# A change to a kernel

A Trainium2 kernel in raw Bass. Each change is traced through the code before it is run; then its result is given, and at the end why.

## The inputs

The reference program's inputs, by name, type and shape:

~~~text
L0_attn_a_x: float32 [4, 1024, 128]
L0_attn_a_Wqkv: float32 [384, 128]
L0_attn_a_bqkv: float32 [384]
L0_attn_a_Wo: float32 [128, 128]
L0_attn_a_bo: float32 [128]
L0_attn_b_W_in: float32 [2, 512, 128]
L0_attn_b_conv_w: float32 [2, 256, 4]
L0_attn_b_conv_b: float32 [2, 256]
L0_attn_b_W_x: float32 [2, 40, 256]
L0_attn_b_W_dt: float32 [2, 256, 8]
L0_attn_b_b_dt: float32 [2, 256]
L0_attn_b_A_log: float32 [2, 256, 16]
L0_attn_b_D: float32 [2, 256]
L0_attn_b_W_out: float32 [2, 128, 256]
L0_ffn_gate_weight: float32 [8, 128]
L0_ffn_shared_gate_up: float32 [1876, 128]
L0_ffn_shared_down: float32 [128, 938]
L0_ffn_experts_gate_up: float32 [8, 1876, 128]
L0_ffn_experts_down: float32 [8, 128, 938]
~~~

## The kernel

This version passes the check below. Parts that the changes do not touch are left out, as marked.

~~~python
from collections import namedtuple
from contextlib import ExitStack
import concourse.bass as bass
from concourse import mybir
import numpy as np
F32 = mybir.dt.float32
BF16 = mybir.dt.bfloat16
I32 = mybir.dt.int32
U32 = mybir.dt.uint32
ALU = mybir.AluOpType
ACT = mybir.ActivationFunctionType
AX = mybir.AxisListType
ds = bass.ds
P = 128
B, T, D = 4, 1024, 128
NT = B * T // P
TPB = T // P
EPS = 1e-5
H, HD = 16, 8
# ... lines 20 to 27 left out
E, I = 8, 938
NC = -(-I // P)
FULL = (NC - 1) * P
ITAIL = I - FULL
TAIL_AT = 64
TAIL = TAIL_AT + ITAIL
GU = 2 * FULL + TAIL
EXPERT = GU + NC * D
CA = 4
LODGERS = 8
SLOTS = 2 * NT + E - 1
UNROLL = 4
QUARTERS = 4
BATCH = 4
# ... lines 42 to 49 left out
STREAMS = 2
XR = 2 * NS + RANK
SEG = 512
PAD = 4
WIDE = PAD + T
DECAYS = 8
Ahead = namedtuple("Ahead", "cols gated hT bank s_first s_up s_gate s_h s_turn s_cols")
def wait(eng, sem, value):
    if isinstance(value, int) and value <= 0:
        return
    eng.wait_ge(sem, value)
def hybrid_block_kernel(nc, a, out):
    ctx = ExitStack()
    with ctx:
        def sb(name, shape, dt=F32, scope=ctx):
            return scope.enter_context(nc.sbuf_tensor(name, shape, dt))
        def sem(name, scope=ctx):
            return scope.enter_context(nc.semaphore(name))
        X = sb("X", [P, NT * D])
        ident = sb("ident", [P, P])
        experts = sb("experts", [P, (E + 1) * EXPERT])
# ... lines 71 to 77 left out
        before = sb("before", [P, P])
# ... lines 79 to 96 left out
        def load_expert(sp, n, done):
            sp.dma_start(experts[:, n * EXPERT:(n + 1) * EXPERT], a["experts"][:, n * EXPERT:(n + 1) * EXPERT]).then_inc(done, 16)
# ... lines 99 to 132 left out
        def row_sums(dve, t):
            dve.bn_stats(row_stats[:, ds(t, 1), :], X[:, ds(t * D, D)]).then_inc(row_summed, 1)
        def whole(x):
            return x
        def variances(dve, s_stats, s_var, of=whole, nth=1, done=None):
# ... lines 138 to 149 left out
        def inverses(dve, s_std, s_rstd, nth=1, of=whole):
            dve.wait_ge(s_std, nth)
            dve.reciprocal(of(rstd[:]), of(rstd[:])).then_inc(s_rstd, 1)
            dve.wait_ge(s_rstd, nth)
        def deviations(act, s_var, s_std, nth=1, of=whole):
            act.wait_ge(s_var, nth)
            act.activation(of(rstd[:]), of(rstd[:]), ACT.Sqrt).then_inc(s_std, 1)
# ... lines 157 to 159 left out
            def own(ins):
                done[0] += 1
                ins.then_inc(s_step, 1)
                pool.wait_ge(s_step, done[0])
# ... lines 164 to 189 left out
        first_up_ps = edge.enter_context(nc.psum_tensor("first_up_ps", [P, 4, SEG], F32))
# ... lines 191 to 201 left out
        def ahead_up(pe, made, c, k):
            at = GU_AT + (k * (NC - 1) + c) * P
            pe.matmul(made.bank(c, k), experts[:, at:at + P], made.cols, start=True, stop=True).then_inc((made.s_first, made.s_up)[k], 1)
        def ahead_gate(act, made, c):
            act.wait_ge(made.s_first, c + 1)
            wait(act, made.s_h, c - 1)
            act.activation(made.gated.rearrange("p (k t) -> p k t", k=2)[:, c % 2, :], made.bank(c, 0), ACT.Silu).then_inc(made.s_gate, 1)
        def ahead_product(dve, made, c):
            dve.wait_ge(made.s_gate, c + 1)
            dve.wait_ge(made.s_up, c + 1)
            dve.tensor_tensor(made.hT[:, c % 2, 0:SEG], made.gated.rearrange("p (k t) -> p k t", k=2)[:, c % 2, :], made.bank(c, 1), ALU.mult).then_inc(made.s_h, 1)
        def attention():
            scope = ExitStack()
            with scope:
                def tb(name, shape, dt=F32):
                    return sb(name, shape, dt, scope)
                def ts(name):
                    spent.append(sem("at_" + name, scope))
                    return spent[-1]
# ... lines 221 to 246 left out
                y_ps = scope.enter_context(nc.psum_tensor("y_ps", [P, H // 2, P], F32))
# ... lines 248 to 257 left out
                s_inv, s_y, s_y_turned = ts("inv"), ts("y"), ts("y_turned")
# ... lines 259 to 274 left out
                def inverses(act, nth, of):
                    act.wait_ge(s_var, nth)
                    act.activation(of(rstd[:]), of(rstd[:]), ACT.Ln).then_inc(s_log, 1)
                    act.wait_ge(s_log, nth)
                    act.activation(of(rstd[:]), of(rstd[:]), ACT.Exp, scale=-0.5).then_inc(s_inverse, 1)
# ... lines 280 to 294 left out
                with nc.Block() as block:
# ... lines 296 to 305 left out
                    def _(pool):
# ... lines 307 to 313 left out
                        def body(n, r):
# ... lines 315 to 321 left out
                            if alive(n, r + 5):
# ... lines 323 to 330 left out
                                pool.tensor_tensor(x, X[:, ds(j * D, D)], mean[:, ds(j, 1)].to_broadcast([P, D]), ALU.subtract).then_inc(s_centred, 1)
                                pool.wait_ge(s_centred, t + 1)
                                pool.tensor_tensor(x, x, rstd[:, ds(j, 1)].to_broadcast([P, D]), ALU.mult).then_inc(s_ln, 1)
# ... lines 334 to 351 left out
                        def tail():
# ... lines 353 to 355 left out
                    def _(act):
# ... lines 357 to 419 left out
                        def tail():
# ... lines 421 to 432 left out
                    def _(dve):
# ... lines 434 to 465 left out
                        def pick(t, ps):
                            dve.wait_ge(s_pv, t + 1)
                            wait(dve, s_y, NW * t)
                            dve.reciprocal(inv[:].rearrange("p (h o) -> p h o", o=2), ps[:, :, PAIR - 2:PAIR]).then_inc(s_inv, 1)
                            dve.wait_ge(s_inv, t + 1)
                            for w in range(NW):
                                q = slice(32 * w, 32 * w + 32)
                                dve.tensor_tensor(y[q, :].rearrange("p (h o e) -> p h o e", o=2, e=HD),
                                                  ps[q, :, 2 * HD * w:2 * HD * (w + 1)].rearrange("p h (o e) -> p h o e", o=2),
                                                  inv[q, :].rearrange("p (h o) -> p h o", o=2).unsqueeze(3).to_broadcast([32, H // 2, 2, HD]), ALU.mult).then_inc(s_y, 1)
# ... lines 476 to 497 left out
                        def tail():
# ... lines 499 to 518 left out
                    def _(pe):
# ... lines 520 to 531 left out
                        def scores(n, r):
# ... lines 533 to 538 left out
                            pe.wait_ge(s_spread, t + 1 if isinstance(t, int) else spread_count)
                            wait(pe, s_mask, t if isinstance(t, int) else mask_count)
# ... lines 541 to 545 left out
                        def body(n, r):
                            if alive(n, r + 1) and not (isinstance(n, int) and at(n, r + 1) == 0):
                                scores(n, r + 1)
                            if alive(n, r - 2):
                                t = at(n, r - 2)
                                pe.wait_ge(s_yT, t + 1)
                                pe.matmul(summed_in(y_ps), yT[:], woT[:], start=True, stop=True).then_inc(s_wo, 1)
# ... lines 553 to 587 left out
                            if isinstance(n, int) and at(n, r) == NEXT - 1:
# ... lines 589 to 600 left out
                            if alive(n, r - 1):
                                t = at(n, r - 1)
                                if not isinstance(t, int):
                                    pe.reg_mov(y_count, NW * t + NW)
                                pe.wait_ge(small_in, SMALL)
                                pe.wait_ge(s_y, NW * t + NW if isinstance(t, int) else y_count)
                                pe.transpose(turned_in(y_ps), y[:], ident[:]).then_inc(s_y_turned, 1)
# ... lines 608 to 614 left out
                        def turn_y(t, ps):
                            pe.wait_ge(s_y, NW * t + NW)
# ... lines 617 to 625 left out
                        def tail():
                            scores(TPB - 1, B - 1)
                            add_up(NEXT - 2, y_ps)
                            pe.wait_ge(s_x, NEXT - 1)
                            products_of(NEXT - 1, y_ps)
# ... lines 631 to 633 left out
                            turn_y(NEXT - 1, y_ps)
                            pe.wait_ge(s_mask, NT)
                            products_of(NEXT, other_y_ps)
                            add_up(NEXT - 1, y_ps)
# ... lines 638 to 642 left out
                            products_of(LAST, y_ps)
# ... lines 644 to 649 left out
                            turn_y(LAST, y_ps)
                            pe.wait_ge(made.s_h, 1)
                            ahead_up(pe, made, 2, 0)
                            add_up(LAST, y_ps)
                            ahead_up(pe, made, 2, 1)
                        run(pe.Fori, body, tail)
        def ffn(n):
            scope = ExitStack()
            with scope:
                def tb(name, shape, dt=F32):
                    return sb(f"f{n}_" + name, shape, dt, scope)
                def ts(name):
                    made = sem(f"f{n}_" + name, scope)
                    if n == 0:
                        spent_ffn.append(made)
                    return made
                def pb(name, shape):
                    return inner.enter_context(nc.psum_tensor(f"f{n}_" + name, shape, F32))
# ... lines 668 to 670 left out
                weights_space = tb("weights", [P, 2 * GU])
# ... lines 672 to 678 left out
                marked = [one_hot(2 * SLOTS) for k in range(2)]
                in_tile = [one_hot(SLOTS) for k in range(2)]
                inner = ExitStack()
                with inner:
# ... lines 683 to 689 left out
                    many = tb("many", [P, max(E * NT, SLOTS * E)])
# ... lines 691 to 704 left out
                    holder = tb("holder", [P, SLOTS])
                    found = tb("found", [P, SLOTS])
                    source = tb("source", [P, SLOTS], I32)
                    home_row = tb("home_row", [P, SLOTS], I32)
                    take = tb("take", [P, 2], I32)
                    expert_f = tb("expert_f", [P, SLOTS])
                    weights_at = tb("weights_at", [P, SLOTS // UNROLL + 1, UNROLL], I32)
                    xin, xT = (shared_space[:, at:at + 2 * D].rearrange("p (k d) -> p k d", k=2) for at in (SEG, SEG + 2 * D)) if n else (tb(x, [P, 2, D]) for x in ("xin", "xT"))
                    back_to = tb("back_to", [P, 2], I32)
                    made = ahead_of[n]
                    gated, hT = made.gated, made.hT
                    out_cols = shared_space[:, 0:SEG] if n else tb("out_cols", [P, SEG])
                    yout = passing[:, SEG:SEG + 2 * D].rearrange("p (k d) -> p k d", k=2) if n else tb("yout", [P, 2, D])
                    up_ps = ps[:, 2:6, :] if n else first_up_ps
                    ta_ps, tb_ps, xt_ps, y_ps = (ps[:, k, :] for k in (0, 1, 6, 7)) if n else (pb(x, [P, SEG]) for x in ("ta_ps", "tb_ps", "xt_ps", "y_ps"))
                    GATE_A, UP_A, GATE_B, UP_B = (up_ps[:, k, :] for k in range(4))
# ... lines 721 to 726 stand in the diff
                    s_r, s_shift, s_rexp, s_taken, s_count, s_route = (ts(x) for x in ("r", "shift", "rexp", "taken", "count", "route"))
                    s_written, s_hot, s_inverted, s_take = ts("written"), ts("hot"), ts("inverted"), ts("take")
                    s_xin, s_tx, s_xT2 = [ts("xin0"), ts("xin1")], ts("tx"), ts("xT")
                    s_upA, s_upB, s_gA, s_gB, s_gZ, s_hA, s_hB = (ts(x) for x in ("upA", "upB", "gA", "gB", "gZ", "hA", "hB"))
                    s_weights, s_down, s_y = (ts(x) for x in ("weights", "down", "y"))
                    s_upS, s_gS, s_hS = made.s_up, made.s_gate, made.s_h
# ... lines 733 to 738 stand in the diff
                    gates = gated[:].rearrange("p (k t) -> p k t", k=2)
                    acts = [hT[:, 0, 0:SEG], hT[:, 1, 0:SEG]]
                    late_cols = scratch
                    DOWN_AT = E * EXPERT + GU
                    LAG = AHEAD
                    def lagging(beside):
                        def after(g, c):
                            k = g * NC + c - LAG
                            if k >= 0:
                                beside(*divmod(k, NC))
# ... lines 749 to 751 left out
                    def columns_of(t, many):
                        return made.cols[:, t * P:(t + many) * P] if t < GROUP else cols[:, t * P:(t + many) * P]
                    def chunk_rows(c):
                        return slice(0, P) if c < NC - 1 else HIGH
                    def shared(chunk, end, groups, after=lambda g, c: None):
                        for k, g in enumerate(groups):
                            for c in range(NC):
# ... lines 759 to 761 left out
                    if n == 0:
                        s_pre, s_pads, s_first_stats, s_first_shift, s_first_ln, s_first_turn = (
                            ts(x) for x in ("pre", "pads", "first_stats", "first_shift", "first_ln", "first_turn"))
                        first_numbers = tb("first_numbers", [P, SHIFT + 1, GROUP])
                        s_first_cols, s_taps, s_first_conv = ts("first_cols"), ts("taps"), ts("first_conv")
                        FIRST_WEIGHTS = 16 * (1 + len(first_weights))
                    EARLY_GROUPS, LATE_GROUPS = range(GROUPS - LATE), range(GROUPS - LATE, GROUPS)
                    def run(fori, body, before=lambda m: None):
                        def turn(m):
                            before(m)
                            for i in range(UNROLL):
                                body(m * UNROLL + i, i % 2, i)
                        turn(0)
                        with fori(1, SLOTS // UNROLL) as m:
                            turn(m)
# ... lines 777 to 782 stand in the diff
                            count = [0]
                            def own(ins):
                                count[0] += 1
                                ins.then_inc(s_r, 1)
                                dve.wait_ge(s_r, count[0])
# ... lines 788 to 837 left out
                            def find_bases():
                                counted = many[:, 0:E * NT].rearrange("p (e t) -> p e t", e=E)
# ... lines 840 to 860 left out
                            def find_experts():
                                ended = many[:, 0:SLOTS * E].rearrange("p (t e) -> p t e", e=E)
                                own(dve.tensor_tensor(ended, ends[:].unsqueeze(1).to_broadcast([P, SLOTS, E]),
                                                      tile_number[:].unsqueeze(2).to_broadcast([P, SLOTS, E]), ALU.is_le))
                                own(dve.tensor_reduce(expert_f[:], ended, AX.X, ALU.add))
                            def place_weights():
                                own(dve.tensor_scalar(expert_f[:], expert_f[:], float(E - 1), None, ALU.min))
                                own(dve.tensor_scalar(expert_f[:], expert_f[:], float(EXPERT), None, ALU.mult))
                                full = SLOTS // UNROLL
                                by_turn = expert_f[:, 0:full * UNROLL].rearrange("p (m i) -> p m i", i=UNROLL)
                                dve.tensor_copy(weights_at[:, 0:full, :], by_turn)
                                dve.tensor_copy(weights_at[:, full, 0:SLOTS % UNROLL], expert_f[:, full * UNROLL:SLOTS]).then_inc(s_route, 1)
                            def mark(b):
                                of = slice(b * BATCH, (b + 1) * BATCH)
                                spread_out = lambda x, width: x[:, of].unsqueeze(2).to_broadcast([P, BATCH, width])
                                wait(dve, s_inverted, b - 1)
                                dve.tensor_tensor(lanes[b % 2], spread_out(lane_of[:], P), lane[:].unsqueeze(1).to_broadcast([P, BATCH, P]), ALU.is_equal)
                                own(dve.tensor_tensor(in_tile[b % 2], spread_out(tile_of[:], SLOTS), tile_number[:].unsqueeze(1).to_broadcast([P, BATCH, SLOTS]), ALU.is_equal))
                                for k in range(2):
                                    ins = dve.tensor_tensor(marked[b % 2][:, :, k * SLOTS:(k + 1) * SLOTS], in_tile[b % 2], spread_out(marks[:, k, :], SLOTS), ALU.mult)
                                ins.then_inc(s_hot, 1)
                            def find_holders():
                                dve.wait_ge(s_inverted, BATCHES)
                                own(dve.tensor_scalar(holder[:], tb_ps[:, 0:SLOTS], float(MARK), None, ALU.mult))
                                own(dve.tensor_tensor(holder[:], holder[:], tb_ps[:, SLOTS:2 * SLOTS], ALU.add))
                                own(dve.tensor_scalar(found[:], holder[:], 1.0, spill[:, 0:1], ALU.is_lt, ALU.mult))
                                own(dve.scalar_tensor_tensor(found[:], holder[:], -1.0, found[:], ALU.add, ALU.add))
                                own(dve.tensor_copy(home_row[:], found[:]))
# ... lines 889 to 896 left out
                            assert len(router) == NC + MARK_AFTER
                            def chunk(g, c, follows):
                                if made_ahead(g, c):
                                    return
                                k = g * NC + c
                                w = chunk_rows(c)
                                up_half = up_ps[w, 2 * (c % 2) + (1 if c < NC - 1 else 0), :]
# ... lines 904 to 908 left out
                            def end(g):
                                dve.wait_ge(s_tS, g + 1)
                                dve.tensor_tensor(X[:, ds(g * SEG, SEG)], X[:, ds(g * SEG, SEG)], ta_ps[:], ALU.add).then_inc(s_xS, 1)
                            def beside(g, c):
                                if g == 0:
                                    if c + 2 < GROUPS:
                                        normalise_rows(c + 2)
                                    elif c == NC - 1:
                                        shift()
                                else:
                                    k = (g - 1) * NC + c
                                    b = k - len(router)
                                    if b < 0:
                                        router[k]()
                                    elif b < BATCHES:
                                        mark(b)
                                    elif b == BATCHES:
# ... lines 926 to 932 stand in the diff
                                if exists(t):
                                    dve.wait_ge(s_gA, t + 1)
                                    dve.tensor_tensor(hT[:, s, A], gated[:, A], UP_A, ALU.mult).then_inc(s_hA, 1)
                                    if exists(t + 3):
                                        dve.wait_ge(s_xin[1 - s], (t + s) * 8 + 16)
                                        dve.tensor_copy(take[:, 1 - s:2 - s], source[:, ds(t + 3, 1)]).then_inc(s_take, 1)
                                    if isinstance(t, int) and t == 0:
                                        end(EARLY_GROUPS[-1])
# ... lines 941 to 953 stand in the diff
                            def combine(first, stop):
                                final = []
                                for j, g, w in SHARES[first:stop]:
                                    if n == 0 and g is G1 and j < NT - GROUP:
                                        final.append(j)
# ... lines 959 to 968 left out
                            def beside_late(g, c):
                                k = (g - LATE_GROUPS[0]) * NC + c - COMBINE_AFTER
                                if 0 <= k * COMBINED < len(SHARES):
                                    combine(k * COMBINED, (k + 1) * COMBINED)
                                if (g, c) == (LATE_GROUPS[-1], NC - 1):
# ... lines 974 to 981 left out
                        def _(act):
                            def copy_columns(g):
                                act.wait_ge(s_turn, g + 1)
                                act.activation(cols[:, g * SEG:(g + 1) * SEG], (ta_ps, tb_ps)[g % 2][:], ACT.Copy).then_inc(s_cols, 1)
# ... lines 986 to 992 left out
                            def chunk(g, c, follows):
                                if made_ahead(g, c):
                                    return
                                k = g * NC + c
                                act.wait_ge(s_upS, k + 1)
                                wait(act, s_hS, k - 1)
                                act.activation(gates[chunk_rows(c), c % 2, :], up_ps[0:P if c < NC - 1 else ITAIL, 2 * (c % 2), :], ACT.Silu).then_inc(s_gS, 1)
                                if follows and c == 0:
                                    copy_out(g - 1)
                            def copy_out(g):
                                act.wait_ge(s_dS, g * NC + NC)
                                wait(act, s_tS, g)
                                act.activation(out_cols[:], y_ps[:], ACT.Copy).then_inc(s_yS, 1)
# ... lines 1006 to 1015 left out
                            def body(t, s, i):
                                if exists(t):
                                    wait(act, s_hA, t)
                                    act.wait_ge(s_upA, t + 1)
                                    act.activation(gated[:, A], GATE_A, ACT.Silu).then_inc(s_gA, 1)
                                    if exists(t + 1):
                                        next_columns(t + 1, 1 - s)
                                    wait(act, s_hB, t)
                                    act.wait_ge(s_upB, t + 1)
                                    act.activation(gated[:, B_], GATE_B[:, 0:WB], ACT.Silu).then_inc(s_gB, 1)
                                    act.activation(gated[HIGH, Z], GATE_Z, ACT.Silu).then_inc(s_gZ, 1)
                                    if isinstance(t, int) and t == 1:
                                        keep_late()
                            run(act.Fori, body)
                            def beside_late(g, c):
# ... lines 1031 to 1036 left out
                                if n == 0 and (g, c) == (LATE_GROUPS[1], 3):
                                    act.wait_ge(s_first_turn, 1)
                                    act.activation(scan_xT[:, 0, PAD:PAD + SEG], tb_ps[:], ACT.Copy).then_inc(s_first_cols, 1)
                            def first_silu(h):
                                act.wait_ge(s_first_conv, h + 1)
                                act.activation(first_u[:, h, :], (tb_ps, xt_ps)[h][:], ACT.Silu, bias=conv_b[:, h:h + 1])
# ... lines 1043 to 1051 left out
                        def _(pe):
                            pe.wait_ge(experts_in, EXPERTS_IN)
                            def turn(g):
                                wait(pe, s_cols, g - 1)
                                pe.wait_ge(s_ln, 1 if g == 1 else g + 1)
                                for i in range(GROUP):
                                    mm = pe.transpose((ta_ps, tb_ps)[g % 2][:, i * P:(i + 1) * P], rows[:, g * GROUP + i, :], ident[:])
# ... lines 1059 to 1065 left out
                            def invert(b):
                                pe.wait_ge(s_hot, b + 1)
                                for k in range(BATCH):
                                    mm = pe.matmul(tb_ps[:, 0:2 * SLOTS], lanes[b % 2][:, k, :], marked[b % 2][:, k, :], start=(b == 0 and k == 0), stop=(b == BATCHES - 1 and k == BATCH - 1), skip_group_check=True)
                                mm.then_inc(s_inverted, 1)
                            def beside(g, c):
# ... lines 1072 to 1075 left out
                                elif (g, c) != (1, COUNT_AFTER):
                                    b = (g - 2) * NC + c - 1 - MARK_AFTER
# ... lines 1078 to 1083 left out
                            def chunk(g, c, follows):
                                k = g * NC + c
                                tokens = late_cols[:, (g - LATE_GROUPS[0]) * SEG:(g - LATE_GROUPS[0] + 1) * SEG] if g in LATE_GROUPS else columns_of(g * GROUP, GROUP)
                                if made_ahead(g, c):
                                    if c:
                                        down(g, c - 1)
                                    return
                                wait(pe, s_hS, k - 1)
                                if c < NC - 1:
                                    for bank, at in ((0, c * P), (1, (NC - 1 + c) * P)):
                                        mm = pe.matmul(up_ps[:, 2 * (c % 2) + bank, :], experts[:, GU_AT + at:GU_AT + at + P], tokens, start=True, stop=True)
                                else:
                                    mm = pe.matmul(up_ps[0:TAIL, 2 * (c % 2), :], experts[:, DOWN_AT - TAIL:DOWN_AT], tokens, start=True, stop=True)
                                mm.then_inc(s_upS, 1)
                                if c:
                                    down(g, c - 1)
                                elif follows:
                                    down(g - 1, NC - 1)
                                if follows and c == 1:
                                    turn_out(g - 1)
                            def down(g, c):
# ... lines 1105 to 1107 left out
                                pe.wait_ge(s_hS, g * NC + (c + 1))
                                pe.matmul(y_ps[:], experts[w, DOWN_AT + c * D:DOWN_AT + (c + 1) * D], acts[c % 2][w], start=(c == 0), stop=(c == NC - 1), skip_group_check=True).then_inc(s_dS, 1)
# ... lines 1110 to 1117 left out
                            def end(g):
                                down(g, NC - 1)
                                turn_out(g)
                            def columns(where, rows, at, width):
                                return experts[0:rows, where + at:where + at + width] if isinstance(where, int) else experts[0:rows, ds(where + at, width)]
                            def up(t, s, chunks):
                                for c in chunks:
                                    bank, col = (0, c * P) if c < CA else (2, (c - CA) * P)
                                    for k, at in ((0, c * P), (1, FULL + c * P)):
                                        mm = pe.matmul(up_ps[:, bank + k, col:col + P], weights[:, s, at:at + P], xT[:, s, :], start=True, stop=True)
                                return mm
                            def up_tail(s):
                                return pe.matmul(up_ps[0:TAIL, 2, WZ], weights[:, s, 2 * FULL:GU], xT[:, s, :], start=True, stop=True)
                            where = {}
                            tile_before = pe.alloc_register(f"f{n}_tile_before")
                            turn_now = [0]
                            def keep_place(m):
                                turn_now[0] = m
                                if not isinstance(m, int) or m > 0:
                                    where[-1] = nc.tensor.snap(tile_before, min_val=0, max_val=(E - 1) * EXPERT)
                            def find(m, first):
                                found_tiles = UNROLL if not isinstance(m, int) or m < SLOTS // UNROLL else SLOTS % UNROLL
                                _, found = nc.values_load_multi_w_load_instructions(weights_at[0:1, ds(m, 1), first:min(first + 2, found_tiles)], engines=[mybir.EngineType.PE], min_val=0, max_val=(E - 1) * EXPERT)
                                where.update(enumerate(found, first))
# ... lines 1142 to 1144 left out
                            def end_early(g):
# ... lines 1146 to 1149 left out
                                down(g, NC - 1)
                            def body(t, s, i):
                                if exists(t):
# ... lines 1153 to 1156 left out
                                    if isinstance(t, int) and t == 0:
                                        turn_out(EARLY_GROUPS[-1])
                                    if exists(t + 1):
                                        turn_in(t + 1, 1 - s)
                                    wait(pe, s_hB, t)
# ... lines 1162 to 1174 stand in the diff
                                    pe.reg_mov(tile_before, where[i])
                            pe.wait_ge(s_cols, 1)
                            shared(chunk, end_early, EARLY_GROUPS, lagging(beside))
                            run(pe.Fori, body, keep_place)
                            pe.wait_ge(s_late, 1)
                            pe.wait_ge(s_y, SLOTS)
                            def beside_late(g, c):
                                if n == 0 and (g, c) == (LATE_GROUPS[1], 2):
                                    pe.wait_ge(s_first_ln, 1)
                                    for t in range(GROUP):
                                        mm = pe.transpose(tb_ps[:, t * P:(t + 1) * P], xn[:, t * P:(t + 1) * P], ident[:])
                                    mm.then_inc(s_first_turn, 1)
                            def convolve_first(h, taps):
                                for k in taps:
                                    at = PAD - TAPS + 1 + k
                                    mm = pe.matmul((tb_ps, xt_ps)[h][:], conv_w[:, 0, k, h * P:(h + 1) * P], scan_xT[:, 0, at:at + SEG], start=(k == 0), stop=(k == TAPS - 1))
                                if taps[-1] == TAPS - 1:
                                    mm.then_inc(s_first_conv, 1)
                            def end_late(g):
# ... lines 1194 to 1197 left out
                                down(g, NC - 1)
# ... lines 1199 to 1205 left out
                        def _(sp):
# ... lines 1207 to 1216 left out
                            for q in range(2):
                                sp.wait_ge(s_home[q], (SLOTS + 1 - q) // 2 * 16)
# ... lines 1219 to 1240 left out
                        def _(pool):
                            result, stored = (pool.alloc_register(f"f{n}_{x}") for x in ("result", "stored"))
                            pool.reg_mov(result, 0)
                            def home(k, s):
                                pool.reg_add(result, result, 1)
                                if not isinstance(k, int):
                                    pool.reg_mov(stored, (k + s) * 8)
                                pool.wait_ge(s_route, 1)
                                pool.wait_ge(s_y, result)
                                wait(pool, s_home[1 - s], (k + s) * 8 if isinstance(k, int) else stored)
                                pool.indirect_dma_start(expert_out[n], bass.IndirectOffsetOnAxis(ap=back_to[:, s:s + 1].bitcast(U32), axis=0),
                                                        yout[:, s, :], None).then_inc(s_home[s], 16)
                            gathered, freed = (pool.alloc_register(f"f{n}_{x}") for x in ("gathered", "freed"))
                            pool.reg_mov(gathered, 0)
                            def gather(t, s):
                                pool.reg_add(gathered, gathered, 1)
                                if not isinstance(t, int):
# ... lines 1258 to 1260 left out
                                wait(pool, s_tx, t - 1 if isinstance(t, int) else freed)
                                pool.indirect_dma_start(xin[:, s, :], None, tokens_out[n], bass.IndirectOffsetOnAxis(ap=take[:, s:s + 1].bitcast(U32), axis=0)).then_inc(s_xin[s], 16)
                            gather(0, 0)
                            gather(1, 1)
                            pool.wait_ge(s_inverted, BATCHES)
                            if n:
# ... lines 1267 to 1290 stand in the diff
                                pool.tensor_tensor(conv_w[:, 0], conv_w[:, 0], in_wT[:, 0:DI].unsqueeze(1).to_broadcast([P, TAPS, DI]), ALU.mult).then_inc(s_pads, 1)
                                pool.memset(scan_xT[:, :, 0:PAD], 0.0).then_inc(s_pads, 1)
                                group_statistics(pool, first_numbers, s_first_stats, s_first_shift, summed[0] + GROUP)
                                pool.wait_ge(s_taps, 16)
        def mamba():
            scope = ExitStack()
            with scope:
                def tb(name, shape, dt=F32):
                    return sb("m_" + name, shape, dt, scope)
                def ts(name):
                    return sem("m_" + name, scope)
# ... lines 1302 to 1319 left out
                hT = tb("hT", [P, STREAMS, WIDE])[:]
# ... lines 1321 to 1338 left out
                s_w, s_skipped, s_zero, s_halves, s_first_dt = ts("w"), ts("skipped"), ts("zeroed"), ts("halves"), ts("first_dt")
                s_stats, s_var, s_std, s_rstd = ts("stats"), ts("var"), ts("std"), ts("rstd")
                s_exp_A, s_neg_A = ts("exp_A"), ts("neg_A")
                s_ln, s_added = ts("ln"), ts("added")
                s_side0, s_side1, s_read0, s_read1 = ts("side0"), ts("side1"), ts("read0"), ts("read1")
                s_silu, s_rows, s_bc, s_rounded, s_less, s_parts = (ts(x) for x in ("silu", "rows", "bc", "rounded", "less", "parts"))
                s_soft, s_dt, s_dtu = ts("soft"), ts("dt"), ts("dtu")
                s_rows_out, s_b_rep, s_away, s_last, s_steps, s_shift = (ts(x) for x in ("rows_out", "b_rep", "away", "last", "steps", "shift"))
                s_c = [ts(f"c{r}") for r in range(C_RING)]
                s_b, s_drive, s_decay, s_state, s_seen, s_acc = ts("b"), ts("drive"), ts("decay"), ts("state"), ts("seen"), ts("acc")
                s_turned, s_back, s_y = ts("turned"), ts("back"), ts("y")
                s_scaled, s_upright, s_hT = ts("scaled"), ts("upright"), ts("hT")
                s_group, s_group_shift, s_group_ln = ts("group"), ts("group_shift"), ts("group_ln")
# ... lines 1352 to 1356 left out
                UNITS = lower[:LEAD] + [x for pair in zip(upper, lower[LEAD:]) for x in pair] + upper[len(lower) - LEAD:]
# ... lines 1358 to 1362 left out
                def columns_in(U, k):
                    l, s, t = UNITS[U]
                    at = PAD + t % C * SEG - HIST + k
                    return (xT if l == 0 else hT)[:, s, at:at + SEG]
# ... lines 1367 to 1400 left out
                with nc.Block() as block:
# ... lines 1402 to 1423 left out
                    def _(pe):
# ... lines 1425 to 1451 left out
                        def rows_of(V):
# ... lines 1453 to 1457 left out
                            if V >= 2:
                                pe.wait_ge(s_y, V - 1)
# ... lines 1460 to 1462 left out
                        def subtract(V, k):
                            pe.wait_ge(s_rounded, V * 2 + k + 1)
                            pe.matmul(SIDE1[0:32], minus[32 * k:32 * k + 32, :], parts[32 * k:32 * k + 32, V % 2, :], start=False, stop=True, skip_group_check=True).then_inc(s_less, 1)
# ... lines 1466 to 1544 left out
                        def project_out(W):
                            l = UNITS[W][0]
                            pe.wait_ge(s_y, W + 1)
# ... lines 1548 to 1555 left out
                        def turn_group():
                            pe.wait_ge(s_group_ln, 1)
                            pe.wait_ge(s_y, N_UNITS - 1)
# ... lines 1559 to 1637 left out
                    def _(act):
# ... lines 1639 to 1693 left out
                        def gated(V, h):
# ... lines 1695 to 1732 left out
                        def projected(W):
                            l, s, t = UNITS[W]
                            if l < NL - 1:
                                at = PAD + t % C * SEG
                                act.wait_ge(s_side0, nth0["out", W] + 1)
                                act.activation(hT[:, s, at:at + SEG], SIDE0, ACT.Copy).then_inc(s_read0, 1)
# ... lines 1739 to 1852 left out
                    def _(pool):
                        pool.memset(hT[:, :, 0:PAD], 0.0).then_inc(s_hT, 1)
# ... lines 1855 to 1893 left out
                    def _(dve):
# ... lines 1895 to 1927 left out
                        def gate_y(W):
                            dve.wait_ge(s_back, W + 1)
                            dve.wait_ge(s_silu, W + 1)
                            dve.tensor_tensor(y, z(W), SIDES, ALU.mult).then_inc(s_y, 1)
# ... lines 1932 to 1986 left out
        ps = second_edge.enter_context(nc.psum_tensor("ps", [P, 8, SEG], F32))
# ... lines 1988 to 1991 left out
        ahead_of.append(Ahead(passing[:, 0:SEG], shared_space[:, NC * P:2 * NC * P], shared_space[:, 2 * NC * P:4 * NC * P].rearrange("p (k f) -> p k f", k=2),
# ... lines 1993 to 1998 left out
def lay_out(v):
# ... lines 2000 to 2005 left out
    o["woT"] = c(f("L0_attn_a_Wo").T)
    o["bo"] = c(f("L0_attn_a_bo").reshape(1, D))
    gate_up = np.concatenate([f("L0_ffn_experts_gate_up"), f("L0_ffn_shared_gate_up")[None]]).transpose(0, 2, 1)
    gate, up = np.split(gate_up, 2, 2)
    space = np.zeros((E + 1, D, TAIL_AT - ITAIL), np.float32)
# ... lines 2011 to 2017 stand in the diff
    w_in = f("L0_attn_b_W_in")
    o["m_inT"] = c(w_in[:, :DI].transpose(2, 0, 1).reshape(D, NL * DI))
    o["m_gateT"] = c(w_in[:, DI:].transpose(2, 0, 1).reshape(D, NL * DI))
    o["m_taps"] = c(f("L0_attn_b_conv_w").reshape(NL, DI, TAPS).transpose(0, 2, 1).reshape(1, -1))
    o["m_conv_b"] = chan(f("L0_attn_b_conv_b"))
# ... lines 2023 to 2036 left out
    o["tile_number"] = np.tile(np.arange(SLOTS, dtype=np.float32), (P, 1))
# ... lines 2038 to 2044 left out
    seen = (k > q) & (k <= q + 32)
    first = seen & ((p[:, None] >= 32) | (k >= 32))
    o["mask"] = c(np.where(np.stack([seen, first], 1), 0, MASKED).astype(np.float32).reshape(P, -1))
# ... lines 2048 to 2058 left out
~~~

## The check

Each version is built for the chip and then run in the instruction-level simulator with its race detector on. The run must end, and the outputs must be finite and agree with the reference within bounds. A version can fail by a data race, a semaphore race, a deadlock, NaN or inf, wrong values, a read of memory that it has not written, or a refusal by the build. The simulator fills memory that was never written with NaN and refuses most reads of bytes that still belong to an earlier tile.

## Change 1, to the kernel above

~~~diff
--- before.py
+++ after.py
@@ -721,6 +721,8 @@
                     A, B_, Z = slice(0, CA * P), slice(CA * P, FULL), slice(FULL, NC * P)
                     WB, WZ = FULL - CA * P, slice(FULL - CA * P, FULL - CA * P + P)
                     GATE_Z, LOW, HIGH = up_ps[0:ITAIL, 2, WZ], slice(0, ITAIL), slice(TAIL_AT, TAIL)
+                    result_ps, tail_rows = (y_ps[:, 0:D], tb_ps[:, 0:D]), (HIGH, LOW)
+                    down_tails = many[:, 0:2 * D].rearrange("p (k d) -> p k d", k=2)
                     s_stats, s_var, s_std, s_rstd = ts("stats"), ts("var"), ts("std"), ts("rstd")
                     s_ln, s_logit = ts("ln"), ts("logit")
                     s_turn, s_cols = made.s_turn, made.s_cols
@@ -733,6 +735,7 @@
                     s_dS = ts("dS")
                     s_yS, s_tS, s_xS, s_late, s_sum = (ts(x) for x in ("yS", "tS", "xS", "late", "sum"))
                     s_home, s_g = [ts("home0"), ts("home1")], [ts(f"g{c}") for c in range(QUARTERS)]
+                    s_tails = ts("tails")
                     GROUPS = NT // GROUP
                     COUNT_AFTER, MARK_AFTER = 5, 6
                     BATCHES = 2 * NT // BATCH
@@ -777,6 +780,10 @@
                         turn(SLOTS // UNROLL)
                     def exists(t):
                         return not isinstance(t, int) or 0 <= t < SLOTS
+                    def finished(t, s):
+                        if isinstance(t, int) and t == SLOTS:
+                            return [(t - 1, 1 - s)]
+                        return [(k, side) for side, k in ((0, t - 2), (1, t - 1)) if exists(k)] if s == 0 else []
                     with nc.Block() as block:
                         @block.vector
                         def _(dve):
@@ -926,7 +933,6 @@
                                         find_holders()
                             shared(chunk, lambda g: None, EARLY_GROUPS, lagging(beside))
                             dve.wait_ge(s_dS, len(EARLY_GROUPS) * NC)
-                            own(dve.memset(hT[:, :, Z], 0.0))
                             dve.wait_ge(s_xin[0], 16)
                             dve.tensor_copy(take[:, 0:1], source[:, 2:3]).then_inc(s_take, 1)
                             def body(t, s, i):
@@ -941,13 +947,12 @@
                                     dve.wait_ge(s_gB, t + 1)
                                     dve.tensor_tensor(hT[:, s, B_], gated[:, B_], UP_B[:, 0:WB], ALU.mult)
                                     dve.wait_ge(s_gZ, t + 1)
-                                    dve.tensor_tensor(hT[HIGH, s, Z], gated[HIGH, Z], up_ps[HIGH, 2, WZ], ALU.mult).then_inc(s_hB, 1)
-                                if exists(t - 1):
-                                    k = t - 1
-                                    wait(dve, s_home[1 - s], (k - (1 - s)) * 8)
-                                    dve.tensor_copy(back_to[:, 1 - s:2 - s], home_row[:, ds(k, 1)])
-                                    dve.wait_ge(s_down, t)
-                                    dve.tensor_copy(yout[:, 1 - s, :], y_ps[:, 0:D]).then_inc(s_y, 1)
+                                    dve.tensor_tensor(hT[tail_rows[s], i // 2, Z], gated[HIGH, Z], up_ps[HIGH, 2, WZ], ALU.mult).then_inc(s_hB, 1)
+                                for k, side in finished(t, s):
+                                    wait(dve, s_home[side], (k - side) * 8)
+                                    dve.tensor_copy(back_to[:, side:side + 1], home_row[:, ds(k, 1)])
+                                    dve.wait_ge(s_down, k + 1)
+                                    dve.tensor_copy(yout[:, side, :], result_ps[side]).then_inc(s_y, 1)
                             run(dve.Fori, body)
                             SHARES = [(j, g, w) for c in range(QUARTERS) for g, w in ((G0, w0), (G1, w1)) for j in range(c * NT // QUARTERS, (c + 1) * NT // QUARTERS)]
                             unsummed = []
@@ -1162,13 +1167,16 @@
                                     up(t, s, range(CA, NC - 1))
                                     up_tail(s).then_inc(s_upB, 1)
                                 if exists(t - 1):
-                                    wait(pe, s_y, t - 1)
+                                    wait(pe, s_y, t - 2)
                                     pe.wait_ge(s_hA, t)
                                     pe.wait_ge(s_hB, t)
-                                    for c in range(NC):
+                                    for c in range(NC - 1):
                                         rhs = columns(where[i - 1], P, GU + c * D, D)
-                                        mm = pe.matmul(y_ps[:, 0:D], hT[:, 1 - s, c * P:(c + 1) * P], rhs, start=(c == 0), stop=(c == NC - 1))
-                                    mm.then_inc(s_down, 1)
+                                        pe.matmul(result_ps[1 - s], hT[:, 1 - s, c * P:(c + 1) * P], rhs, start=(c == 0), stop=False, skip_group_check=True)
+                                for k, side in finished(t, s):
+                                    w, pair = tail_rows[side], (i - 1) % UNROLL // 2
+                                    pe.wait_ge(s_tails, k + 1)
+                                    pe.matmul(result_ps[side], hT[w, pair, Z], down_tails[w, pair, :], start=False, stop=True, skip_group_check=True).then_inc(s_down, 1)
                                 if i % 2 == 0 and exists(t):
                                     find(turn_now[0], i)
                                 if i == UNROLL - 1 and exists(t):
@@ -1267,24 +1275,26 @@
                                 pool.wait_ge(lodgers_in, 16 * LODGERS)
                             else:
                                 pool.wait_ge(experts_in, EXPERTS_IN)
-                            def fetch(t, s, where):
+                            def fetch(t, s, pair, where):
                                 wait(pool, s_upB, t - 1)
                                 pool.tensor_copy(weights[:, s, :], experts[:, ds(where, GU)]).then_inc(s_weights, 1)
+                                wait(pool, s_down, t - 3)
+                                pool.tensor_copy(down_tails[tail_rows[s], pair, :], experts[tail_rows[s], ds(where + GU + FULL, D)]).then_inc(s_tails, 1)
                             def turn(m):
                                 found_tiles = UNROLL if not isinstance(m, int) or m < SLOTS // UNROLL else SLOTS % UNROLL
                                 _, found = nc.values_load_multi_w_load_instructions(weights_at[0:1, ds(m, 1), 0:found_tiles], engines=[mybir.EngineType.Pool], min_val=0, max_val=(E - 1) * EXPERT)
                                 for i, where in enumerate(found):
                                     t = m * UNROLL + i
-                                    fetch(t, i % 2, where)
+                                    fetch(t, i % 2, i // 2, where)
                                     if exists(t + 2):
                                         gather(t + 2, i % 2)
-                                    if not isinstance(t, int) or t >= 2:
-                                        home(t - 2, i % 2)
+                                    if not isinstance(t, int) or t >= 3:
+                                        home(t - 3, (i + 1) % 2)
                             turn(0)
                             with pool.Fori(1, SLOTS // UNROLL) as m:
                                 turn(m)
                             turn(SLOTS // UNROLL)
-                            for t in range(SLOTS - 2, SLOTS):
+                            for t in range(SLOTS - 3, SLOTS):
                                 home(t, t % 2)
                             if n == 0:
                                 pool.wait_ge(s_pre, FIRST_WEIGHTS)
@@ -2011,7 +2021,7 @@
     down = np.concatenate([f("L0_ffn_experts_down"), f("L0_ffn_shared_down")[None]]).transpose(0, 2, 1)
     full = down[:, :FULL].reshape(E + 1, NC - 1, P, D).transpose(0, 2, 1, 3).reshape(E + 1, P, FULL)
     tail = np.zeros((E + 1, P, D), np.float32)
-    tail[:, TAIL_AT:TAIL] = down[:, FULL:]
+    tail[:, :ITAIL] = tail[:, TAIL_AT:TAIL] = down[:, FULL:]
     o["experts"] = c(np.concatenate([gate[..., :FULL], up[..., :FULL], gate[..., FULL:], space, up[..., FULL:], full, tail], 2).transpose(1, 0, 2).reshape(P, -1))
     o["gateT"] = c(f("L0_ffn_gate_weight").T)
     chan = lambda x: c(x.reshape(NL, HALF, P, -1).transpose(2, 0, 1, 3).reshape(P, -1))
~~~

### Trace

1. Hunks, in order.
   - Names: `result_ps` (first 128 columns of `y_ps` and `tb_ps`), `tail_rows = (HIGH, LOW)`, and `down_tails`, a view of `many[:, 0:256]`.
   - Semaphore `s_tails`.
   - `finished(t, s)`, the list of tiles closed at a step.
   - Vector: the memset of `hT[:, :, Z]` goes.
   - Vector: the tail product goes to `hT[tail_rows[s], i // 2, Z]`, and results are copied in pairs.
   - Tensor: seven full chunks per tile, then tail matmuls of 42 rows, with `wait(pe, s_y, t - 2)`.
   - Pool: `fetch` also copies the expert's down tail, and `home` lags by three.
   - `lay_out`: the down tail stands in rows 0:42 as well as 64:106.

2. Constants. FULL = 896, ITAIL = 42, TAIL = 106, GU = 1792 + 106 = 1898, EXPERT = 2922, SLOTS = 71. Thus 71 // 4 = 17, and the last turn runs t = 68 to 71 with 71 not existing. HIGH is 64:106 and LOW is 0:42. `many` has max(256, 568) = 568 columns, so `down_tails` at 2 × 128 fits.

3. Does `finished` cover each tile once? At t = 0 both candidates are negative and fail `exists`. At t = 2 it gives (0, 0), (1, 1); at t = 4, (2, 0), (3, 1). Odd steps give nothing, except t = 71, which gives (70, 0). At t = 70 it gives (68, 0), (69, 1). All 71 tiles come out in ascending order, so `s_down` and `s_y` count tiles in order.

4. Do the pair indices agree? The product and `fetch` use i // 2: tiles with i = 0, 1 in pair 0, and i = 2, 3 in pair 1. Tensor uses `(i - 1) % UNROLL // 2`, which groups left to right: i = 2 gives 0; i = 0 gives 3 // 2 = 1; i = 3 at t = 71 gives 1, and tile 70 has i = 2, pair 1. Side 0 is HIGH, side 1 LOW, in all three places. The match holds.

5. Operands of the tail matmul. `hT[w, pair, Z]` is 42 × 128 and `down_tails[w, pair, :]` is 42 × 128, both starting at partition 64 or both at 0. The product reads `gated[HIGH, Z]` in SBUF and `up_ps` in PSUM at partition 64, and for odd tiles writes at partition 0. Only one input is in PSUM. The Trainium skill's Vector page judges the output's start quadrant separately from the inputs' and only holds such an instruction; it does not forbid it. Pool touches SBUF only.

6. Are bytes read that nobody wrote, now that the memset is gone? The main loop is `range(NC - 1)`, columns 0 to 895, written by the A and B_ products. The tail reads just the 42 rows which the product writes. `down_tails` gets the same 42 rows from Pool, and Tensor waits `s_tails` at k + 1. Nothing needs the zeroed rows.

7. Offset of the tail: where + 1898 + 896 = where + 2794, and 128 more ends at where + 2922, the end of the expert. `full` holds 7 × 128 = 896 columns after GU, so `tail` starts there. The chained numpy assignment puts the same (9, 42, 128) values in both row ranges. The lower copy is what LOW needs. The shared expert's `down` row slice `w` is set in left-out lines; `chunk_rows` points to HIGH there.

8. PSUM accumulation. A tile's first chunk has `start=True`; its tail has `start=False` into the same columns. Could another start clear the bits between? Tile 0 starts in `y_ps` at step 1; tile 1 starts in `tb_ps` at step 2; then the tails follow. These are two banks, so the zero regions differ. The HIGH and LOW matmuls, which sit on different row tiles and may overlap, write different banks also.

9. Is `tb_ps` free by step 2? `find_holders` reads it on Vector before the loop with `own` waits, and Tensor waits `s_hB` at 2 before tile 1's matmuls. Earlier uses precede `invert`, which wrote the bank itself. Afterwards Tensor's `pe.wait_ge(s_y, SLOTS)` precedes the late groups. No printed loop line uses `tb_ps` otherwise; `turn_in` is left out.

10. Overwriting a result. At step t the chunks of tile t - 1 overwrite tile t - 3's side, and `s_y >= t - 2` says tile t - 3 was copied. Step 5: tile 4 into `y_ps`, needs s_y 3, tile 2 copied; Vector does it at step 4. Step 6: tile 5 into `tb_ps`, needs 4, tile 3 copied, also at step 4.

11. Overwriting `hT[:, s, A]`. Formerly Vector waited `s_down` for tile t - 2 before step t. Now for even t that tile's chunks run at odd step t - 1, with no increment. What orders tile 4's write after tile 2's chunks at step 3? Vector waits `s_gA >= 5`; ACT's Silu waits `s_upA >= 5`. Tile 4's up matmuls belong to step 4, after step 3's chunks on Tensor (the exact `s_upA` line is left out). The Trainium skill's Tensor page says that matmuls start and complete in program order, so the increment implies the chunks ended. B_ goes the same way through `s_upB` and `s_gB`.

12. Overwriting the tail slots. The `hT` tail of tile t replaces t - 4. Vector itself waited `s_down` for t - 4 at step t - 2 or t - 3. For `down_tails`, Pool waits `s_down >= t - 3`, which is tiles up to t - 4 done. Tile 4: s_down 1, tile 0 done. Exact.

13. Does `down_tails` collide with `many` in routing? `find_bases` and `find_experts` use it on Vector before any `mark`, since `router[k]()` runs for b < 0. The marks feed `s_hot`, then `s_inverted`, and Pool waits `s_inverted` at BATCHES before turn 0. No later printed use of `many` exists; lines 691 to 704 are left out.

14. Deadlock, first trips. Pool fetches 0, 1, 2 and 3 need `s_down` of 0 or less. Tensor step 2 needs `s_tails` 1 and 2: fetched. Pool then does gather(5), which needs take from Vector step 2, set before that step's copies, and home(0), which needs s_y 1 from step 2. fetch(4) needs s_upB 3 and s_down 1, both from step 2. It closes.

15. Middle trip, even T. Vector at step T copies k = T - 2, which needs home(T - 4), issued in Pool's trip T - 1. For k = T - 1 it needs home(T - 3), issued in Pool's trip T. That trip needs s_upB T - 1, take from Vector step T - 1, `s_tx` from step T - 1, and s_y T - 2, reached at step T - 2. None needs the rest of Vector's step T. Had `home` lagged more, this would be tighter; at three it closes.

16. Ends and counts. The last turn issues home 65, 66, 67 and the final loop 68, 69, 70; home(t - 3, (i + 1) % 2) gives the right side: t = 3 gives side 0. `result` counts 1 to 71. Waits on `s_home` keep their old formula per tile, one DMA per side in flight between Vector's waits, so no increment is mixed. `own` counts itself, so removing the memset does not shift its own waits.

17. Lodgers. Where they lie is left out. Pool's new reads stand after `lodgers_in` or `experts_in`, so what Pool reads is ordered for either pass. An overlap of a lodger with rows 0:42 of the tail is not shown by any printed line.

18. Forecast. No fault is found. The riskiest new access is Vector's write of `hT[:, s, A]` without a preceding `s_down` wait; `act.wait_ge(s_upA, t + 1)` with in-order matmul completion closes it. Left are the hidden uses of `many` and `tb_ps`, where a race would be the likeliest failure. The version is expected to pass.

Verdict before the run: it passes the check (chance of passing: 79 in 100).

### Result

The version failed with a data race.

~~~text
RaceCondition: Serialization hazard (Pool instruction with Q7 core 4 reading SBUF partitions 64-79 then Pool instruction with Q7 core 0 reading SBUF partitions 64-79): the earlier instruction completes at semaphore $164 >= 16 and engine Pool has only waited for $164 >= 0 when the current instruction issues; two Q7 cores both reading, or both writing, the same 16 SBUF partitions at the same time can corrupt data and hang the Pool engine (seen on trn2 hardware). Make the Pool engine wait for the earlier instruction's completion before it issues the current one.
Earlier instruction:
I-5184 :  PL DMACopy out=[dt.float32@f0_xin_set:[[256, 128], [1, 128]]] in=[dt.float32@tokens_0_set:[[128, 4096], [1, 128]], dt.uint32@f0_take_set:[[2, 128], [1, 1]], R[Pool_last_index_5182]] queue=qPoolDynamic mode=Copy oob_is_err=True cce_op=AluOpType.bypass single_packet=False ant_dge_precooked=False  update:S[f0_xin0]+=16
Current instruction:
I-5235 :  PL TensorCopy out=[dt.float32@f0_many_set+36352:[[568, 42], [1, 128]]] in=[dt.float32@experts_set:R[Pool_tmp_5240][[26298, 42], [1, 128]]]  update:S[f0_tails]++1
~~~

## Trying a fix

The message pairs an earlier gather into `xin`, completing at `f0_xin0`, with the new 42-row copy into `many`. Both read SBUF partitions 64-79: the gather's `take` offsets through Q7 core 4, the copy through core 0. Offset 36352 = 64 * 568 shows that the copy starts at partition 64. Pool compute cores are counted from an operand's start, so `tail_rows[s]` = HIGH in `fetch` sets this off; Pool has waited for 0 of the gather's 16. The preceding full-row `weights` copy has the same core mismatch. Every Pool tail copy must start at partition 0, which cures all such pairs without added waits. Copying 0:106 into a shared pair would overwrite the odd tile's LOW rows, so four slots are needed; 4 * 128 = 512 columns fit `many`'s 568.

~~~diff
--- before.py
+++ after.py
@@ -723,5 +723,5 @@
                     GATE_Z, LOW, HIGH = up_ps[0:ITAIL, 2, WZ], slice(0, ITAIL), slice(TAIL_AT, TAIL)
                     result_ps, tail_rows = (y_ps[:, 0:D], tb_ps[:, 0:D]), (HIGH, LOW)
-                    down_tails = many[:, 0:2 * D].rearrange("p (k d) -> p k d", k=2)
+                    down_tails = many[:, 0:UNROLL * D].rearrange("p (k d) -> p k d", k=UNROLL)
                     s_stats, s_var, s_std, s_rstd = ts("stats"), ts("var"), ts("std"), ts("rstd")
                     s_ln, s_logit = ts("ln"), ts("logit")
@@ -1177,5 +1177,5 @@
                                     w, pair = tail_rows[side], (i - 1) % UNROLL // 2
                                     pe.wait_ge(s_tails, k + 1)
-                                    pe.matmul(result_ps[side], hT[w, pair, Z], down_tails[w, pair, :], start=False, stop=True, skip_group_check=True).then_inc(s_down, 1)
+                                    pe.matmul(result_ps[side], hT[w, pair, Z], down_tails[w, 2 * pair + side, :], start=False, stop=True, skip_group_check=True).then_inc(s_down, 1)
                                 if i % 2 == 0 and exists(t):
                                     find(turn_now[0], i)
@@ -1280,5 +1280,6 @@
                                 pool.tensor_copy(weights[:, s, :], experts[:, ds(where, GU)]).then_inc(s_weights, 1)
                                 wait(pool, s_down, t - 3)
-                                pool.tensor_copy(down_tails[tail_rows[s], pair, :], experts[tail_rows[s], ds(where + GU + FULL, D)]).then_inc(s_tails, 1)
+                                w = slice(0, tail_rows[s].stop)
+                                pool.tensor_copy(down_tails[w, 2 * pair + s, :], experts[w, ds(where + GU + FULL, D)]).then_inc(s_tails, 1)
                             def turn(m):
                                 found_tiles = UNROLL if not isinstance(m, int) or m < SLOTS // UNROLL else SLOTS % UNROLL
~~~

Both copies now start at partition 0, so core k meets partitions 16k to 16k+15 as in the gather and the `weights` copy. Slot `2 * pair + side` equals the tile number modulo 4 on Pool and Tensor, including tile 70 in slot 2, and `s_down >= t - 3` frees tile t - 4's slot. No allocation or count changes. The remaining risk is a left-out use of `many`'s columns 256:512, a lodger in the tail rows, or another fault that the first one hid. Chance of passing: 77 in 100.

The patched version passed the check.

The run confirms that the printed race is gone and that no second fault shows in the check; the patched version was not run on a chip. The patch cures the fault: the core mapping itself changes, with no added wait. The three hunks were run only together. It gives up compactness: 512 columns of `many` instead of 256, and 106 rows per even tile's copy. "must start at partition 0" is too strong: a completion wait by Pool would also serve. "four slots are needed" holds only with Pool's waits as they stand: two shared slots would need at least the even tile's copy to wait until tile t - 3 is done as well.

## Why change 1 failed

The settled rule decides: in a Pool compute instruction the cores are counted from the operand's start partition. The full-height `weights[:, s, :]` copy was protected from the gathers by its start at 0, not by any wait. A chip would be exposed: the message says that such reads can corrupt data and hang the Pool engine. The Trainium skill's GPSIMD page agrees that consecutive Pool instructions are no barrier between cores.

The trace in hindsight. Step 5 passed over the fault. It judged `experts[tail_rows[s], ...]` and `down_tails[tail_rows[s], pair, :]` with "Pool touches SBUF only", which settles legality and not ordering between cores. Steps 12, 13 and 14 compared Pool only with other engines, and step 18 named a Vector write as the riskiest access. Step 17 concluded from `lodgers_in` and `experts_in` that "what Pool reads is ordered"; those waits say nothing of whether the gathers issued before them have finished reading their offsets.

The printed code was enough: `HIGH` starts at `TAIL_AT = 64`, the gathers and the weights copy before it cover the partitions from 0, and `gather(0, 0)`, `gather(1, 1)` and the weights copy stand before the first tail copy with no printed Pool wait on `s_xin` or `s_weights`.

The slot numbering of step 4 and the reuse distance of step 12 hold, and the patched version rests on both.

To carry over. When a change adds a Pool compute instruction or moves the start of one of its operands, count its cores from that start. Compare them with the Pool instructions before it and after it that read or write the same 16 partitions. Where a different core serves those partitions and both instructions read them, or both write them, a wait for the earlier instruction's completion or an explicit drain on Pool must come before the later one is issued.
